# A change to a kernel

A Trainium2 kernel in raw Bass. Each change is traced through the code before it is run; then its result is given, and at the end why.

## The inputs

From the reference program:

~~~python
kernel_name = 'mk_xattn_ffn_d1_seqx_r4_953d0d'
~~~

The reference program's inputs, by name, type and shape:

~~~text
x: float32 [16, 256, 256]
fside_BxSxS_0: float32 [16, 256, 256]
ctx_1024: float32 [16, 256, 256]
L0_xattn_Wq: float32 [256, 256]
L0_xattn_bq: float32 [256]
L0_xattn_Wk: float32 [256, 256]
L0_xattn_bk: float32 [256]
L0_xattn_Wv: float32 [256, 256]
L0_xattn_bv: float32 [256]
L0_xattn_Wp: float32 [256, 256]
L0_xattn_bp: float32 [256]
L0_ffn_w_router: float32 [256, 8]
L0_ffn_w_gating: float32 [256, 8]
L0_ffn_w_gate: float32 [8, 256, 1024]
L0_ffn_w_up: float32 [8, 256, 1024]
L0_ffn_w_down: float32 [8, 1024, 256]
~~~

## The kernel

This version passes the check below. Parts that the changes do not touch are left out, as marked.

~~~python
from contextlib import ExitStack
import concourse.bass as bass
from concourse import mybir
ALU = mybir.AluOpType
ACT = mybir.ActivationFunctionType
AX = mybir.AxisListType
F32 = mybir.dt.float32
F32R = mybir.dt.float32r
# ... lines 9 to 15 stand in the diff
def kernel_body(nc, x, ctx1, ctx2, Wq, bq, Wk, bk, Wv, bv, Wp, bp, w_router, w_gating,
                              w_gate, w_up, w_down, out):
    B, N, D = x.shape
    E, _, F = w_gate.shape
    HD = 16
    H = D // HD
    QT = N // P
    KC = 4
    NK = KC * P
# ... lines 25 to 35 stand in the diff
    DVE_LOW = (1, 3, 5, 7)
    SCALE = float(HD) ** -0.5
    T = B * N
    assert (N, D, H, B) == (256, 256, 16, 16) and F == 1024 and E == 8
# ... lines 40 to 42 left out
    FC = 2
    UF = FC * P
    UPE = F // UF
    EXPERT = F // P
    GROUP = E * EXPERT
    FSTEPS = GROUPS * GROUP
    UNITS = FSTEPS // FC
    ADDS = (E - 1) * DC
    FTURNS = FSTEPS // STEPS
    START = GB * STEPS + 19
# ... lines 53 to 58 stand in the diff
    x_v, c1_v, c2_v = rows(x), rows(ctx1), rows(ctx2)
    out_v = out.rearrange("b (t p) d -> p (b t) d", p=P)
    x1_v = d_x1.rearrange("(t p) d -> p t d", p=P)
    with ExitStack() as ctx:
        def sem(name):
            return ctx.enter_context(nc.semaphore(name))
        def sb(name, shape, dt=F32):
            return ctx.enter_context(nc.sbuf_tensor(name, shape, dt))
        def pb(name, shape, dt=F32):
            return ctx.enter_context(nc.psum_tensor(name, shape, dt))
        with ExitStack() as early:
            def raw(name, shape, dt=F32):
                return early.enter_context(nc.sbuf_tensor(name, shape, dt))
            wraw = raw("wraw", [P, 4, DC, D])
            rraw = raw("rraw", [P, DC, 2 * E])
        Pt = [sb(f"Pt{i}", [P, 2 * N]) for i in range(RING)]
# ... lines 75 to 88 stand in the diff
        ve = sb("ve", [P, QT])
        rstd = sb("rstd", [P, QT])
        XN = sb("XN", [P, QT, D])
        X2 = sb("X2", [P, QT, D])
        C1 = sb("C1", [P, QT, D])
# ... lines 94 to 105 stand in the diff
        VS = sb("VS", [P, KC, H, VW], BF16)
        vres = sb("vres", [P, KC, 4 * HD])
        negmax = sb("negmax", [P, 2, 4])
        avs = sb("avs", [P, OCT, HD])
        rsum = sb("rsum", [P, OCT])
        ATT = sb("ATT", [P, QT, D])
        X1 = sb("X1", [P, QT, D])
# ... lines 113 to 127 left out
        cwT = sb("cwT", [E, N])
# ... lines 129 to 132 left out
        ps_m = pb("ps_m", [P, 512])
        ps_g, ps_u = ps_s[1], ps_t[1]
        stage_w = sb("stage_w", [P, 3, 2, UF])
        W = [dict(g=(sb(f"wg_hi{n}", [P, DC, UF], F32R), sb(f"wg_lo{n}", [P, DC, UF], F32R)),
# ... lines 137 to 147 left out
        class Count:
            def __init__(self, name, per):
                self.sem, self.per = sem(name), per
# ... lines 151 to 156 left out
        d_ps = sem("d_ps"); wout_done = sem("wout_done"); acc_done = sem("acc_done")
# ... lines 158 to 163 stand in the diff
        xr_in = Count("xr_in", 16); xb_done = Count("xb_done", 1)
        x1_out = Count("x1_out", 16); cw_out = Count("cw_out", 16)
        st_done = Count("st_done", 2); mv_done = Count("mv_done", 5); ve_done = Count("ve_done", 1)
# ... lines 167 to 178 stand in the diff
        t_ps = Count("t_ps", 32); exp_done = Count("exp_done", 32)
        lo_dve = Count("lo_dve", STEPS // OCT * len(DVE_LOW)); lo_pool = Count("lo_pool", STEPS - lo_dve.per)
        av_ps = Count("av_ps", 32)
        avs_done = Count("avs_done", 4); rsum_done = Count("rsum_done", 4); att_done = Count("att_done", 4)
# ... lines 183 to 186 left out
        x2T_ps = Count("x2T_ps", 1); x2T_h = Count("x2T_h", 1); x2T_l = Count("x2T_l", 1)
        lg_ps = Count("lg_ps", 1); lgs_done = Count("lgs_done", 1); lmax_done = Count("lmax_done", 1); ldif_done = Count("ldif_done", 1)
        lexp_done = Count("lexp_done", 2); lsum_done = Count("lsum_done", 1)
# ... lines 190 to 202 stand in the diff
                if (self.b + d) * count.per + nth > 0:
                    eng.wait_ge(count.sem, (self.b + d) * count.per + nth)
            def at(self, d):
# ... lines 206 to 209 left out
        def wait_for(eng, counter, nth):
            if nth > 0:
                eng.wait_ge(counter, nth)
# ... lines 213 to 237 stand in the diff
            if b == -1:
                present = [(FIRST_AT[name][k] if name in FIRST_AT else s, name, k, d) for s, name, k, d in present]
# ... lines 240 to 256 left out
        def score_bank(j):
            return ps_s[0] if j - AHEAD >= START else ps_s[j % 2]
# ... lines 259 to 290 left out
        def by_dve(i):
# ... lines 292 to 304 stand in the diff
        block = ctx.enter_context(nc.Block())
        @block.sync
# ... lines 307 to 313 stand in the diff
                        load_bias(2)
                    if n == 3:
                        eng.dma_start(VF[:, QT:KC, :], one(c2_v, Turn(-1), 1)).then_inc(c2_in.sem, 16)
# ... lines 317 to 319 left out
                eng.dma_start(rraw[:, :, 0:E], w_router.rearrange("(c p) n -> p c n", p=P)).then_inc(w_in[4], 16)
# ... lines 321 to 326 stand in the diff
                for step in range(STEPS):
# ... lines 328 to 347 left out
                    if step == 24 and turn.has(-1):
                        turn.wait(eng, cwT_done, -1, 1)
                        eng.dma_start(d_cw[:, bass.ds((turn.b - 1) * N, N)], cwT[:]).then_inc(cw_out.sem, 16)
                    f = turn.f(step)
# ... lines 352 to 357 stand in the diff
                        batch = turn.closed * GB + (step - 24) // 2
                        eng.wait_ge(y_done, batch + 1)
                        eng.dma_start(out_v[:, bass.ds(batch * QT, QT), :],
                                      yt[batch % GB][:].rearrange("p (t n) -> p t n", n=D)).then_inc(y_out[batch % GB], 16)
# ... lines 362 to 403 left out
        def _(pe):
# ... lines 405 to 407 left out
            def project(ps, col, width, a, t, w):
                n, last = 0, 3 * DC - 1
                for act, wt in passes(a, w):
                    for c in range(DC):
                        mm = pe.matmul(ps[:, col:col + width], act[:, c, t * P:(t + 1) * P], wt[:, c, :],
                                       start=(n == 0), stop=(n == last))
                        n += 1
                return mm
# ... lines 416 to 422 left out
            def transpose_in(ps, src):
                for c in range(DC):
                    for t in range(QT):
# ... lines 426 to 433 stand in the diff
                if name == "xT":
                    turn.wait(pe, xn_done, 1, QT)
                    transpose_in(ps, XN).then_inc(xT_ps.sem, 1)
                elif name == "cT":
                    turn.wait(pe, c1_in, 1, 16)
                    if turn.b == -1:
                        pe.wait_ge(ident_done, 2)
                    transpose_in(ps, C1).then_inc(cT_ps.sem, 1)
                elif name == "q":
                    turn.wait(pe, xT_h, 1, 1)
# ... lines 444 to 484 stand in the diff
                elif name == "o":
                    turn.wait(pe, aT_h, -1, 1)
                    turn.wait(pe, aT_l, -1, 1)
                    if turn.b == 1:
                        pe.wait_ge(w_low, 5)
                    for t in range(QT):
                        mm = project(ps, t * D, D, (zT_hi, zT_lo), t, (wp_hi, wp_lo))
                    mm.then_inc(o_ps.sem, 1)
                elif name == "y":
                    g = turn.closed
                    pe.wait_ge(acc_done, ADDS * (g + 1))
                    for t in range(QT):
                        for c in range(DC):
                            mm = pe.transpose(ps[:, t * D + c * P:t * D + (c + 1) * P], acc[:, c, k, t * P:(t + 1) * P], ident[:])
# ... lines 499 to 563 left out
            def body(turn):
                for step in range(STEPS):
# ... lines 566 to 575 left out
                    for i in range(first, first + 4) if turn.has(d) and first % 4 == 0 else ():
# ... lines 577 to 586 left out
                        for kc in range(KC):
                            slot = (i // 4 * KC + kc) % RING
                            col = (h % 2) * N + qt * P
                            hi = Pt[slot][:].bitcast(BF16)
                            pe.matmul(a, hi[:, 2 * col + 1:2 * (col + P):2], VS[:, kc, h, :],
                                      start=(kc == 0), stop=False)
                            mm = pe.matmul(a, Pt_lo[slot][:, col:col + P], VS[:, kc, h, :],
                                           start=False, stop=(kc == KC - 1))
                        mm.then_inc(av_ps.sem, 1)
                    name, k, d, one, freed = misc(turn, step)
                    if name:
                        do_misc(turn, name, k, d, one, freed)
# ... lines 599 to 610 stand in the diff
                        pair, kc = i // KC, i % KC
                        if kc == 0:
                            turn.wait(pe, qm_done, 0, 2 * pair + 2)
# ... lines 614 to 620 stand in the diff
        def _(act):
# ... lines 622 to 629 left out
            def weights_high(n, unit):
                act.wait_ge(fw_in[n], 16 * (unit + 1))
                counter, per = ((g_ps, FC), (u_ps, FC), (d_ps, DC * FC))[n]
# ... lines 633 to 643 left out
                high_of(0)
# ... lines 645 to 659 stand in the diff
                    if f == 0:
# ... lines 661 to 667 left out
                    if (turn.b, step) in EARLY_WEIGHTS:
# ... lines 669 to 691 stand in the diff
                        if step == at + 2 and turn.has(d):
                            turn.wait(act, v_r, d, o + 1)
                            act.activation(v_part(o, 1), v_rest(), ACT.Copy).then_inc(v_2.sem, 1)
                    if step == 18 and turn.has(-1):
# ... lines 696 to 698 left out
                        for g, scale in enumerate((1.0, GATE_SCALE)):
                            act.activation(lexp[:, :, g, :], ldif[:, :, g, :], ACT.Exp,
                                           scale=scale).then_inc(lexp_done.sem, 1)
                    name, k, d, one, _ = misc(turn, step)
                    ps = bank(one) if name else None
# ... lines 704 to 710 stand in the diff
                        turn.wait(act, used[0], d - 1, used[1])
                        if name == "x2T":
                            wait_for(act, u_ps, GROUP * ((turn.b - 1) // GB - 1))
                        if name == "aT" and turn.has(0):
                            turn.wait(act, q_ps, 0, 1)
# ... lines 716 to 741 stand in the diff
                        act.activation(cwT[:], ps[0:E, 0:N], ACT.Copy).then_inc(cwT_done.sem, 1)
                    if turn.has(0):
                        i = step
                        turn.wait(act, t_ps, 0, i + 1)
# ... lines 746 to 751 left out
        def _(dve):
            parts = [(wkv_hi[:, :, 0:D], wkv_lo[:, :, 0:D], wraw[:, 0]), (wkv_hi[:, :, D:2 * D], wkv_lo[:, :, D:2 * D], wraw[:, 1]),
                     (wq_hi[:], wq_lo[:], wraw[:, 2]), (wp_hi[:], wp_lo[:], wraw[:, 3]), (wr[:, :, 0, :], wr[:, :, 1, :], rraw[:])]
# ... lines 755 to 761 stand in the diff
                                         op0=ALU.add, op1=ALU.mult).then_inc(gate_done, 1)
# ... lines 763 to 769 left out
            def weigh_output(f, c):
# ... lines 771 to 775 left out
                if e == 0:
                    wait_for(dve, y_ps, GB * g)
                    part = acc[:, c].rearrange("p k n -> p (k n)")
# ... lines 779 to 834 left out
            def body(turn):
                for step in range(STEPS):
# ... lines 837 to 839 left out
                    if f is not None and f + 1 < FSTEPS:
                        gate_of(f + 1)
# ... lines 842 to 850 stand in the diff
                        norm_stats(turn, 2, 23, step, X, x_in, st, mv, ve, st_done, mv_done, ve_done, rstd_done)
                    d, i = item_at(step, 1 - BEHIND)
                    if turn.has(d) and i % OCT == OCT - 1:
# ... lines 854 to 879 left out
                    ps = bank(one) if name else None
# ... lines 881 to 887 stand in the diff
                        turn.wait(dve, used[0], d - 1, used[1])
                        dve.tensor_tensor(lo[:], ps[:].rearrange("p (c n) -> p c n", n=N), hi[:].bitcast(F32),
                                          ALU.subtract).then_inc(lo_c.sem, 1)
                    if name == "y":
# ... lines 892 to 914 stand in the diff
                        dve.tensor_tensor(X1[:], ps[:].rearrange("p (t n) -> p t n", n=D), X1[:],
                                          ALU.add).then_inc(x1_done.sem, 1)
# ... lines 917 to 920 left out
                    if name == "lg":
                        parts = ps[:, 0:QT * 4 * E].rearrange("p (t s e) -> p t s e", t=QT, s=2)
                        lg = lgs[:].rearrange("p t (g e) -> p t g e", g=2)
# ... lines 924 to 944 left out
                    if turn.has(d) and by_dve(i):
                        turn.wait(dve, exp_done, d, i + 1)
                        slot = i % RING
# ... lines 948 to 951 left out
        def _(pool):
            pool.memset(ident[:], 0.0).then_inc(ident_done, 1)
            pool.wait_ge(ident_done, 1)
            pool.affine_select(out=ident[:], in_=ident[:], compare_op=ALU.not_equal, fill=1.0, base=0,
# ... lines 956 to 964 stand in the diff
            def take_off(turn, d, o, s, src, part_done, res, res_done):
                turn.wait(pool, part_done, d, o + 1)
                pool.tensor_tensor(res, src, v_part(o, s), ALU.subtract).then_inc(res_done.sem, 1)
            def weights_low(n, unit):
                hi, lo = W[unit % 2]["gud"[n]]
# ... lines 970 to 987 left out
            def body(turn):
                for step in range(STEPS):
                    d, i = item_at(step, AHEAD - 1)
                    if turn.has(d) and i % 4 == 3:
# ... lines 992 to 1005 left out
                        pool.tensor_tensor(rest, nm, cols[:, :, :, 2 * HD], ALU.subtract).then_inc(mq_m.sem, 1)
                        turn.wait(pool, mq_m, d, 2 * pair + 2)
                        pool.tensor_tensor(cols[:, :, :, 2 * HD + 2], rest, cols[:, :, :, 2 * HD + 1],
                                           ALU.subtract).then_inc(mq_l.sem, 1)
# ... lines 1010 to 1016 stand in the diff
                        turn.wait(pool, x2_done, -2, QT)
# ... lines 1018 to 1023 left out
                    if turn.has(d) and not by_dve(i):
                        turn.wait(pool, exp_done, d, i + 1)
                        slot = i % RING
                        pool.tensor_tensor(Pt_lo[slot][:], Pt[slot][:], Pt[slot][:].bitcast(BF16)[:, 1::2],
                                           ALU.subtract).then_inc(lo_pool.sem, 1)
                    for o, at, d in v_at(turn):
                        if step == at and turn.has(d):
                            turn.wait(pool, v_3, d, o)
# ... lines 1032 to 1052 stand in the diff
                    if f is not None:
                        weights_ahead(f)
# ... lines 1055 to 1079 left out
~~~

## The check

Each version is built for the chip and then run in the instruction-level simulator with its race detector on. The run must end, and the outputs must be finite and agree with the reference within bounds. A version can fail by a data race, a semaphore race, a deadlock, NaN or inf, wrong values, a read of memory that it has not written, or a refusal by the build. The simulator fills memory that was never written with NaN and refuses most reads of bytes that still belong to an earlier tile.

## Change 1, to the kernel above

~~~diff
--- before.py
+++ after.py
@@ -9,7 +9,7 @@
 F16 = mybir.dt.float16
 BF16 = mybir.dt.bfloat16
 P = 128
-SLOTS = 4
+ROWS = 32
 LN_EPS = 1e-5
 CW_EPS = 1e-9
 GATE_SCALE = 10.0
@@ -25,11 +25,12 @@
     DC = D // P
     STEPS = H * QT
     AHEAD = 8
-    QRING = 4
     BEHIND = 5
     RING = 8
     PAIRS = H // 2
-    HS = SLOTS * HD
+    HS = 2 * ROWS
+    TOP = 3 * ROWS
+    GP = PAIRS // 2
     VW = 3 * HD + 1
     OCT = 8
     NOCT = STEPS // OCT
@@ -53,6 +54,8 @@
     CLOSED = START // STEPS + GB
     assert FTURNS == GB * GROUPS
     d_x1 = nc.dram_tensor("d_x1", [T, D], F32, kind="Internal").ap()
+    d_k = nc.dram_tensor("d_k", [B, 2, D, NK], F32, kind="Internal").ap()
+    d_q = nc.dram_tensor("d_q", [B, 2, D, N], F32, kind="Internal").ap()
     d_cw = nc.dram_tensor("d_cw", [E, T], F32, kind="Internal").ap()
     def rows(a):
         return a.rearrange("b (t p) d -> b p t d", p=P)
@@ -75,14 +78,14 @@
         Pt_lo = [sb(f"Pt_lo{i}", [P, 2 * N], F16) for i in range(RING)]
         ident = sb("ident", [P, P])
         zeros = sb("zeros", [P, 4, 16])
-        ident_r = sb("ident_r", [P, P], F32R)
         ident_b = sb("ident_b", [P, P], BF16)
         neg_half = sb("neg_half", [P, QT])
         wq_hi, wq_lo = sb("wq_hi", [P, DC, D], F32R), sb("wq_lo", [P, DC, D], F32R)
         wkv_hi, wkv_lo = sb("wkv_hi", [P, DC, 2 * D], F32R), sb("wkv_lo", [P, DC, 2 * D], F32R)
         wp_hi, wp_lo = sb("wp_hi", [P, DC, D], F32R), sb("wp_lo", [P, DC, D], F32R)
         wr = sb("wr", [P, DC, 2, 2 * E], F32R)
-        bias = sb("bias", [P, 4, D])
+        bias = sb("bias", [P, 2, D])
+        bT = sb("bT", [P, 2, DC])
         X = sb("X", [P, QT, D])
         st = sb("st", [P, QT, 6])
         mv = sb("mv", [P, QT, 6])
@@ -94,12 +97,11 @@
         xT_hi, xT_lo = sb("xT_hi", [P, DC, N], F32R), sb("xT_lo", [P, DC, N], F32R)
         zT_hi, zT_lo = xT_hi, xT_lo
         cT_hi, cT_lo = sb("cT_hi", [P, DC, N], F32R), sb("cT_lo", [P, DC, N], F32R)
-        QF = sb("QF", [P, QT, D])
-        KVM = sb("KVM", [P, QT + KC, D])
-        KF, VF = KVM[:, 0:QT, :], KVM[:, QT:QT + KC, :]
-        qstack = sb("qstack", [P, QT * H, SLOTS, HD], F32R)
-        kstack = sb("kstack", [P, KC * H, SLOTS, HD], F32R)
-        QTs = sb("QTs", [P, QRING, 2, N], F32R)
+        VF = sb("VF", [P, KC, D])
+        qT_hi, qT_lo = sb("qT_hi", [P, DC, N], F32R), sb("qT_lo", [P, DC, N], F32R)
+        kT_hi, kT_lo = sb("kT_hi", [P, DC, NK], F32R), sb("kT_lo", [P, DC, NK], F32R)
+        QTs = sb("QTs", [P, PAIRS, 2, N], F32R)
+        key_rows = sb("key_rows", [P, NK])
         mq = [sb(f"mq{i}", [P, QT, P], BF16) for i in range(2)]
         mrest = sb("mrest", [P, 4])
         KTs = sb("KTs", [P, PAIRS, NK], F32R)
@@ -158,6 +160,7 @@
         y_ps = sem("y_ps"); y_done = sem("y_done")
         x1t_in = [sem(f"x1t_in{k}") for k in range(GB)]; y_out = [sem(f"y_out{k}") for k in range(GB)]
         w_in = [sem(f"w_in{n}") for n in range(5)]; b_in = [sem(f"b_in{m}") for m in range(4)]; b_scaled = sem("b_scaled")
+        rows_in = sem("rows_in"); rows_clear = sem("rows_clear")
         ident_done = sem("ident_done"); const_ready = sem("const_ready")
         w_high = sem("w_high"); w_low = sem("w_low")
         x_in = Count("x_in", 16); c1_in = Count("c1_in", 16); c2_in = Count("c2_in", 16)
@@ -167,12 +170,13 @@
         rstd_done = Count("rstd_done", 1); xn_done = Count("xn_done", 2)
         xT_ps = Count("xT_ps", 1); xT_h = Count("xT_h", 1); xT_l = Count("xT_l", 1)
         cT_ps = Count("cT_ps", 1); cT_h = Count("cT_h", 1); cT_l = Count("cT_l", 1)
-        q_ps = Count("q_ps", 1); q_done = Count("q_done", 1)
-        kv_ps = Count("kv_ps", 2); kv_done = Count("kv_done", 2)
-        qs_h = Count("qs_h", 1); qs_l = Count("qs_l", 1)
-        ks_h = Count("ks_h", 1); ks_l = Count("ks_l", 1); ms_h = Count("ms_h", 1); ms_l = Count("ms_l", 1)
-        qT_ps = Count("qT_ps", 8); qT_done = Count("qT_done", 16)
-        kT_ps = Count("kT_ps", 8); kT_done = Count("kT_done", 8)
+        q_ps = Count("q_ps", 1); q_h = Count("q_h", 2); q_l = Count("q_l", 2)
+        k_ps = Count("k_ps", 1); k_h = Count("k_h", 2); k_l = Count("k_l", 2)
+        k_out = Count("k_out", 32); q_out = Count("q_out", 32)
+        m_ps = Count("m_ps", 1); m_h = Count("m_h", 1); m_l = Count("m_l", 1)
+        v_ps = Count("v_ps", 1); v_done = Count("v_done", 1)
+        k_in = [Count(f"k_in{g}", 16 * 3) for g in range(2)]
+        q_in = [Count(f"q_in{g}", 16 * 7) for g in range(2)]
         v_1 = Count("v_1", 4); v_r = Count("v_r", 4); v_2 = Count("v_2", 4); v_3 = Count("v_3", 4)
         s_ps = Count("s_ps", 32); max_done = Count("max_done", 32)
         mq_h = Count("mq_h", 8); mq_m = Count("mq_m", 16); mq_l = Count("mq_l", 8); qm_ps = Count("qm_ps", 8); qm_done = Count("qm_done", 16)
@@ -190,13 +194,12 @@
         cprod_done = Count("cprod_done", 1); csum_done = Count("csum_done", 2)
         cden_done = Count("cden_done", 1); crec_done = Count("crec_done", 1); cw_done = Count("cw_done", 1)
         cwT_ps = Count("cwT_ps", 1); cwT_done = Count("cwT_done", 1)
-        CONSTS = 9
+        CONSTS = 7
         LAST = (START + FSTEPS) // STEPS
         class Turn:
             def __init__(self, b):
                 self.b = b
                 self.closed = (b - CLOSED) // GB if b >= CLOSED and (b - CLOSED) % GB == 0 else None
-                self.qs_at, self.ks_at, self.ms_at = (10, 8, 5) if b == -1 else (18, 12, 13)
             def has(self, d):
                 return 0 <= self.b + d < B
             def wait(self, eng, count, d, nth):
@@ -213,25 +216,18 @@
         def turns(body):
             for b in range(-2, LAST + 1):
                 body(Turn(b))
-        ITEMS = [(0, "kT", 5, 0), (1, "kT", 6, 0), (2, "qq", 1, 0), (3, "cT", 0, 1), (4, "kT", 7, 0), (5, "aT", 0, -1),
-                 (6, "qq", 2, 0), (8, "o", 0, -1), (9, "kv", 0, 1), (10, "qq", 3, 0), (11, "kv", 1, 1), (13, "xT", 0, 1),
-                 (14, "qq", 4, 0), (15, "x2T", 0, -1), (16, "q", 0, 1), (17, "lg", 0, -1), (18, "qq", 5, 0), (19, "kT", 0, 1),
-                 (20, "kT", 1, 1), (21, "y", 0, 0), (22, "qq", 6, 0), (23, "cwT", 0, -1), (24, "y", 1, 0), (25, "kT", 2, 1),
-                 (26, "qq", 7, 0), (27, "kT", 3, 1), (28, "kT", 4, 1), (30, "qq", 0, 1)]
-        FIRST_AT = {"cT": (1,), "xT": (2,), "kv": (4, 6), "q": (9,)}
-        def q_ahead(k, d):
-            return (k + 2) % PAIRS, d + (k + 2) // PAIRS
+        ITEMS = [(1, "cT", 0, 1), (2, "qm", 1, 0), (4, "k", 0, 1), (5, "aT", 0, -1), (6, "qm", 2, 0), (8, "o", 0, -1),
+                 (9, "v", 0, 1), (10, "qm", 3, 0), (11, "xT", 0, 1), (12, "m", 0, 1), (13, "q", 0, 1), (14, "qm", 4, 0),
+                 (15, "x2T", 0, -1), (17, "lg", 0, -1), (18, "qm", 5, 0), (21, "y", 0, 0), (22, "qm", 6, 0),
+                 (23, "cwT", 0, -1), (24, "y", 1, 0), (26, "qm", 7, 0), (30, "qm", 0, 1)]
+        FIRST_AT = {"cT": (1,), "xT": (2,), "k": (4,), "m": (6,), "q": (7,), "v": (9,)}
         def released(b, name, k, d):
             turn = Turn(b)
             if name == "y":
                 return [] if turn.closed is None else [(y_done, turn.closed * GB + k + 1)]
-            if name == "qq":
-                ahead, da = q_ahead(k, d)
-                freed = [(d, qm_done, 2 * k + 2), (da, qT_done, 2 * ahead + 2)]
-                return [(count.sem, (b + at) * count.per + nth) for at, count, nth in freed if turn.has(at)]
-            count, nth = {"kT": (kT_done, k + 1), "kv": (kv_done, k + 1), "xT": (xT_l, 1), "cT": (cT_l, 1), "aT": (aT_l, 1),
-                          "x2T": (x2T_l, 1), "q": (q_done, 1), "o": (x1_done, 1), "lg": (ldif_done, 1),
-                          "cwT": (cwT_done, 1)}[name]
+            count, nth = {"qm": (qm_done, 2 * k + 2), "k": (k_l, 2), "m": (m_l, 1), "v": (v_done, 1), "xT": (xT_l, 1),
+                          "cT": (cT_l, 1), "aT": (aT_l, 1), "x2T": (x2T_l, 1), "q": (q_l, 2), "o": (x1_done, 1),
+                          "lg": (ldif_done, 1), "cwT": (cwT_done, 1)}[name]
             return [(count.sem, (b + d) * count.per + nth)] if turn.has(d) else []
         def items_of(b):
             present = [(s, name, k, d) for s, name, k, d in ITEMS if released(b, name, k, d)]
@@ -292,13 +288,6 @@
             return i % OCT in DVE_LOW
         def low_parts(i, dve):
             return sum(by_dve(j) == dve for j in range(i))
-        def slots(stack, t, a, b, step):
-            return stack[:, t * H:(t + QT) * H, a:b:step, :]
-        def heads_twice(flat):
-            v = flat.rearrange("p t (h d) -> p (t h) d", d=HD)
-            return v.unsqueeze(2).broadcast_to([P, QT * H, 2, HD])
-        def heads(flat):
-            return flat.rearrange("p t (h d) -> p (t h) d", d=HD)
         def raw_weights(n):
             w = stage_w[:, n]
             return w.rearrange("p c (k n) -> p (c k) n", n=D) if n == 2 else w
@@ -307,7 +296,12 @@
         def _(eng):
             def first_loads():
                 def load_bias(m):
-                    eng.dma_start(bias[:, m], (bq, bk, bv, bp)[m].rearrange("(o n) -> o n", o=1).broadcast_to([P, D])).then_inc(b_in[m], 16)
+                    if m < 2:
+                        for c in range(DC):
+                            eng.dma_start(bT[:, m, c:c + 1], (bq, bk)[m][bass.ds(c * P, P)].rearrange("(p o) -> p o", o=1)).then_inc(b_in[m], 16)
+                    else:
+                        eng.dma_start(bias[:, m - 2], (bv, bp)[m - 2].rearrange("(o n) -> o n", o=1)
+                                      .broadcast_to([P, D])).then_inc(b_in[m], 16)
                 for n, w in enumerate((Wk, Wv, Wq, Wp)):
                     if n == 2:
                         load_bias(1)
@@ -321,6 +315,35 @@
                 eng.dma_start(rraw[:, :, E:2 * E], w_gating.rearrange("(c p) n -> p c n", p=P)).then_inc(w_in[4], 16)
                 for n in range(3):
                     load_weights(n, 0)
+                eng.wait_ge(const_ready, CONSTS)
+                eng.dma_start(KTs[TOP:P].bitcast(F32), key_rows[TOP:P].unsqueeze(1).broadcast_to([ROWS, PAIRS, NK])).then_inc(rows_in, 16)
+            def store_keys(turn, d):
+                turn.wait(eng, k_l, d, 2)
+                turn.wait(eng, m_l, d, 1)
+                for n, part in enumerate((kT_hi, kT_lo)):
+                    eng.dma_start(d_k[turn.b + d, n].rearrange("(c p) n -> p c n", p=P), part[:].bitcast(F32)).then_inc(k_out.sem, 16)
+            def store_queries(turn, d):
+                turn.wait(eng, q_l, d, 2)
+                for n, part in enumerate((qT_hi, qT_lo)):
+                    eng.dma_start(d_q[turn.b + d, n].rearrange("(c p) n -> p c n", p=P), part[:].bitcast(F32)).then_inc(q_out.sem, 16)
+            def place_keys(turn, d, g):
+                turn.wait(eng, k_out, d, 32)
+                turn.wait(eng, t_ps, d - 1, 2 * OCT * (g + 1))
+                for slot, part in enumerate((0, 1, 0)):
+                    eng.dma_start(KTs[slot * ROWS:(slot + 1) * ROWS, g * GP:(g + 1) * GP, :].bitcast(F32),
+                                  d_k[turn.b + d, part, bass.ds(g * P, P)].rearrange("(a r) n -> r a n", r=ROWS)).then_inc(k_in[g].sem, 16)
+            def place_queries(turn, d, g):
+                turn.wait(eng, q_out, d, 32)
+                turn.wait(eng, t_ps, d - 1, 2 * OCT * (g + 1))
+                if turn.b == -1:
+                    eng.wait_ge(const_ready, CONSTS)
+                pairs = slice(g * GP, (g + 1) * GP)
+                for slot, part in enumerate((0, 0, 1)):
+                    src = d_q[turn.b + d, part, bass.ds(g * P, P)].rearrange("(a h r) n -> h r a n", h=2, r=HD)
+                    for h in range(2):
+                        r = slot * ROWS + h * HD
+                        eng.dma_start(QTs[r:r + HD, pairs, h, :].bitcast(F32), src[h]).then_inc(q_in[g].sem, 16)
+                eng.dma_start(QTs[TOP:TOP + 3, pairs].bitcast(F32), QTs[TOP + 3:TOP + 6, pairs].bitcast(F32)).then_inc(q_in[g].sem, 16)
             def one(v, turn, d):
                 return v[turn.at(d)].rearrange("o p t d -> p (o t) d")
             def body(turn):
@@ -352,6 +375,19 @@
                     if f is not None:
                         weights_ahead(f)
                         combine_ahead(f)
+                    first = turn.b == -1
+                    if turn.has(1) and step == (10 if first else 14):
+                        store_keys(turn, 1)
+                    if turn.has(1) and step == (10 if first else 15):
+                        store_queries(turn, 1)
+                    if turn.has(1) and step == (11 if first else 17):
+                        place_keys(turn, 1, 0)
+                    if turn.has(1) and step == (11 if first else 19):
+                        place_queries(turn, 1, 0)
+                    if turn.has(0) and step == 1:
+                        place_keys(turn, 0, 1)
+                    if turn.has(0) and step == 3:
+                        place_queries(turn, 0, 1)
                     if step in (10, 12) and turn.closed is not None:
                         load_residual(turn.closed, (step - 10) // 2)
                     if step in (24, 26) and turn.closed is not None:
@@ -426,8 +462,16 @@
                         mm = pe.transpose(ps[:, c * N + t * P:c * N + (t + 1) * P],
                                           src[:, t, c * P:(c + 1) * P], ident[:])
                 return mm
-            def stack_block(stack, t, pair):
-                return stack[:, t * H + 2 * pair:t * H + 2 * pair + 2].rearrange("p h s d -> p (h s d)")
+            def project_across(ps, col, a, w):
+                (act, act_lo), (wt, wt_lo) = a, w
+                for m in range(DC):
+                    n, last = 0, 3 * DC - 1
+                    for tok, half in ((act, wt), (act, wt_lo), (act_lo, wt)):
+                        for c in range(DC):
+                            mm = pe.matmul(ps[:, m * N:(m + 1) * N], half[:, c, col + m * P:col + (m + 1) * P], tok[:, c, :],
+                                           start=(n == 0), stop=(n == last))
+                            n += 1
+                return mm
             def do_misc(turn, name, k, d, one, freed):
                 ps = bank(one)
                 wait_all(pe, freed)
@@ -444,41 +488,31 @@
                     turn.wait(pe, xT_l, 1, 1)
                     if turn.b == -1:
                         pe.wait_ge(w_low, 3)
-                    for t in range(QT):
-                        mm = project(ps, t * D, D, (xT_hi, xT_lo), t, (wq_hi, wq_lo))
-                    mm.then_inc(q_ps.sem, 1)
-                elif name == "kv":
+                    project_across(ps, 0, (xT_hi, xT_lo), (wq_hi, wq_lo)).then_inc(q_ps.sem, 1)
+                elif name == "k":
+                    turn.wait(pe, cT_h, 1, 1)
+                    turn.wait(pe, cT_l, 1, 1)
+                    if turn.b == -1:
+                        pe.wait_ge(w_low, 1)
+                    project_across(ps, 0, (cT_hi, cT_lo), (wkv_hi, wkv_lo)).then_inc(k_ps.sem, 1)
+                elif name == "m":
+                    turn.wait(pe, c2_in, 1, 16)
+                    transpose_in(ps, VF[:, QT:KC, :]).then_inc(m_ps.sem, 1)
+                elif name == "v":
                     turn.wait(pe, cT_h, 1, 1)
                     turn.wait(pe, cT_l, 1, 1)
                     if turn.b == -1:
                         pe.wait_ge(w_low, 2)
-                    project(ps, 0, 2 * D, (cT_hi, cT_lo), k, (wkv_hi, wkv_lo)).then_inc(kv_ps.sem, 1)
-                elif name == "kT":
+                    for t in range(QT):
+                        mm = project(ps, t * D, D, (cT_hi, cT_lo), t, (wkv_hi[:, :, D:2 * D], wkv_lo[:, :, D:2 * D]))
+                    mm.then_inc(v_ps.sem, 1)
+                elif name == "qm":
                     if turn.b == -1:
-                        pe.wait_ge(ident_done, 4)
-                        pe.wait_ge(const_ready, CONSTS)
-                    if k == 0:
-                        for count in (ks_h, ks_l, ms_h, ms_l):
-                            turn.wait(pe, count, 1, 1)
-                    for t in range(KC):
-                        mm = pe.transpose(ps[:, t * P:(t + 1) * P].bitcast(F32R), stack_block(kstack, t, k),
-                                          ident_r[:])
-                    mm.then_inc(kT_ps.sem, 1)
-                elif name == "qq":
-                    if turn.has(d):
-                        turn.wait(pe, mq_l, d, k + 1)
-                        for t in range(QT):
-                            mm = pe.matmul(ps[:, t * P:(t + 1) * P], mq[k % 2][:, t, :], ident_b[:], start=True, stop=True)
-                        mm.then_inc(qm_ps.sem, 1)
-                    pair, da = q_ahead(k, d)
-                    if turn.has(da):
-                        if pair == 0:
-                            turn.wait(pe, qs_h, da, 1)
-                            turn.wait(pe, qs_l, da, 1)
-                        for t in range(QT):
-                            mm = pe.transpose(ps[:, N + t * P:N + (t + 1) * P].bitcast(F32R),
-                                              stack_block(qstack, t, pair), ident_r[:])
-                        mm.then_inc(qT_ps.sem, 1)
+                        pe.wait_ge(ident_done, 3)
+                    turn.wait(pe, mq_l, d, k + 1)
+                    for t in range(QT):
+                        mm = pe.matmul(ps[:, t * P:(t + 1) * P], mq[k % 2][:, t, :], ident_b[:], start=True, stop=True)
+                    mm.then_inc(qm_ps.sem, 1)
                 elif name == "aT":
                     turn.wait(pe, att_done, -1, NOCT)
                     transpose_in(ps, ATT).then_inc(aT_ps.sem, 1)
@@ -599,12 +633,15 @@
                     d, i = item_at(step, AHEAD)
                     if turn.has(d):
                         h, qt = i // QT, i % QT
-                        if i % 4 == 0:
-                            turn.wait(pe, kT_done, d, h // 2 + 1)
-                            turn.wait(pe, qT_done, d, 2 * (h // 2) + 2)
+                        if i % (4 * GP) == 0:
+                            g = i // (4 * GP)
+                            if turn.b + d == 0:
+                                pe.wait_ge(rows_in, 16)
+                            turn.wait(pe, k_in[g], d, k_in[g].per)
+                            turn.wait(pe, q_in[g], d, q_in[g].per)
                         j = (turn.b + d) * STEPS + i
                         wait_scores_read(pe, j)
-                        pe.matmul(score_bank(j)[:], QTs[:, h // 2 % QRING, h % 2, qt * P:(qt + 1) * P],
+                        pe.matmul(score_bank(j)[:], QTs[:, h // 2, h % 2, qt * P:(qt + 1) * P],
                                   KTs[:, h // 2, :], start=True, stop=True).then_inc(s_ps.sem, 1)
                     if turn.has(0):
                         i = step
@@ -614,7 +651,7 @@
                         j = turn.b * STEPS + i
                         wait_keys_read(pe, j)
                         pe.matmul(key_bank(j)[:], KTs[:, pair, kc * P:(kc + 1) * P],
-                                  QTs[:, pair % QRING].rearrange("p h n -> p (h n)"),
+                                  QTs[:, pair].rearrange("p h n -> p (h n)"),
                                   start=True, stop=True).then_inc(t_ps.sem, 1)
             turns(body)
         @block.scalar
@@ -645,15 +682,11 @@
             parts = [(wkv_hi[:, :, 0:D], wraw[:, 0]), (wkv_hi[:, :, D:2 * D], wraw[:, 1]), (wq_hi[:], wraw[:, 2]),
                      (wp_hi[:], wraw[:, 3]), (wr[:, :, 0, :], rraw[:])]
             act.wait_ge(ident_done, 2)
-            act.activation(ident_r[:], ident[:], ACT.Copy).then_inc(ident_done, 1)
             act.activation(ident_b[:], ident[:], ACT.Copy).then_inc(ident_done, 1)
-            act.wait_ge(const_ready, 2)
-            act.activation(QTs[:].rearrange("p r h n -> p (r h n)"), zeros[:, 0, 0:1].broadcast_to([P, QRING * 2 * N]),
-                           ACT.Copy).then_inc(const_ready, 1)
             def split_high(n):
                 hi, raw = parts[n]
                 act.wait_ge(w_in[n], 32 if n == 4 else 16)
-                act.activation(hi, raw, ACT.Copy).then_inc(w_high, 1)
+                act.activation(hi, raw, ACT.Copy, scale=SCALE if n == 2 else 1.0).then_inc(w_high, 1)
             def body(turn):
                 for step in range(STEPS):
                     f = turn.f(step)
@@ -669,23 +702,10 @@
                         weights_high(*EARLY_WEIGHTS[turn.b, step])
                     for n in HIGH_AT.get((turn.b, step), ()):
                         split_high(n)
-                    if step == turn.qs_at and turn.has(1):
-                        turn.wait(act, q_done, 1, 1)
-                        turn.wait(act, qT_ps, 0, PAIRS)
-                        act.activation(slots(qstack, 0, 0, 2, 1), heads_twice(QF[:]), ACT.Copy).then_inc(qs_h.sem, 1)
-                    if step == turn.ks_at and turn.has(1):
-                        turn.wait(act, kv_done, 1, QT)
-                        turn.wait(act, kT_ps, 0, PAIRS)
-                        act.activation(slots(kstack, 0, 0, 4, 3), heads_twice(KF), ACT.Copy).then_inc(ks_h.sem, 1)
-                    if step == turn.ms_at and turn.has(1):
-                        turn.wait(act, c2_in, 1, 16)
-                        turn.wait(act, kT_ps, 0, PAIRS)
-                        act.activation(slots(kstack, QT, 0, 4, 3), heads_twice(VF[:, QT:KC, :]),
-                                       ACT.Copy).then_inc(ms_h.sem, 1)
                     for o, at, d in v_at(turn):
                         if step == at and turn.has(d):
                             if o == 0:
-                                turn.wait(act, kv_done, d, QT)
+                                turn.wait(act, v_done, d, 1)
                                 turn.wait(act, c2_in, d, 16)
                             turn.wait(act, av_ps, d - 1, OCT * (o + 1))
                             act.activation(v_part(o, 0), v_source(o), ACT.Copy).then_inc(v_1.sem, 1)
@@ -704,7 +724,7 @@
                     if name in ("xT", "cT", "aT", "x2T"):
                         d, full, hi, out_c, used = {
                             "xT": (1, xT_ps, xT_hi, xT_h, (q_ps, 1)),
-                            "cT": (1, cT_ps, cT_hi, cT_h, (kv_ps, QT)),
+                            "cT": (1, cT_ps, cT_hi, cT_h, (v_ps, 1)),
                             "aT": (-1, aT_ps, zT_hi, aT_h, (o_ps, 1)),
                             "x2T": (-1, x2T_ps, tokens(turn.b - 1)[0], x2T_h, (lg_ps, 1))}[name]
                         turn.wait(act, full, d, 1)
@@ -716,26 +736,24 @@
                         if name == "xT" and turn.has(-1):
                             turn.wait(act, o_ps, -1, 1)
                         act.activation(hi[:], ps[:].rearrange("p (c n) -> p c n", n=N), ACT.Copy).then_inc(out_c.sem, 1)
-                    if name == "kT":
-                        turn.wait(act, kT_ps, d, k + 1)
-                        turn.wait(act, t_ps, d - 1, 4 * k + 4)
-                        act.activation(KTs[:, k, :], ps[:], ACT.Copy).then_inc(kT_done.sem, 1)
-                    if name == "qq":
-                        pair, da = q_ahead(k, d)
+                    if name in ("k", "q"):
+                        full, hi, out_c, b_at, used = {"k": (k_ps, kT_hi, k_h, 1, k_out), "q": (q_ps, qT_hi, q_h, 0, q_out)}[name]
                         if turn.b == -1:
-                            act.wait_ge(const_ready, CONSTS)
-                        if turn.has(da):
-                            turn.wait(act, qT_ps, da, pair + 1)
-                        if turn.has(d):
-                            turn.wait(act, qm_ps, d, k + 1)
-                            for h in range(2):
-                                top = slice(HS * h + 2 * HD, HS * h + 2 * HD + 3)
-                                act.activation(QTs[top, k % QRING, h, :], ps[top, 0:N], ACT.Copy).then_inc(qm_done.sem, 1)
-                        if turn.has(da):
-                            turn.wait(act, t_ps, da, KC * (pair - QRING + 1))
-                            for h in range(2):
-                                r = slice(HS * h, HS * h + HS)
-                                act.activation(QTs[r, pair % QRING, h, :], ps[r, N:2 * N], ACT.Copy).then_inc(qT_done.sem, 1)
+                            act.wait_ge(*((b_in[1], 32) if name == "k" else (b_scaled, 1)))
+                        turn.wait(act, full, 1, 1)
+                        turn.wait(act, used, 0, 32)
+                        for m in range(DC):
+                            act.activation(hi[:, m, 0:N], ps[:, m * N:(m + 1) * N], ACT.Identity,
+                                           bias=bT[:, b_at, m:m + 1]).then_inc(out_c.sem, 1)
+                    if name == "m":
+                        turn.wait(act, m_ps, 1, 1)
+                        turn.wait(act, k_out, 0, 32)
+                        act.activation(kT_hi[:, :, N:NK], ps[:].rearrange("p (c n) -> p c n", n=N), ACT.Copy).then_inc(m_h.sem, 1)
+                    if name == "qm":
+                        turn.wait(act, qm_ps, d, k + 1)
+                        for h in range(2):
+                            act.activation(QTs[TOP:TOP + 3, k, h, :], ps[HS * h + ROWS:HS * h + ROWS + 3, 0:N],
+                                           ACT.Copy).then_inc(qm_done.sem, 1)
                     if name == "cwT":
                         turn.wait(act, cwT_ps, -1, 1)
                         turn.wait(act, cw_out, -2, 16)
@@ -755,7 +773,8 @@
             def split_low(n):
                 hi, lo, raw = parts[n]
                 dve.wait_ge(w_high, n + 1)
-                dve.tensor_tensor(lo, raw, hi.bitcast(F32), ALU.subtract).then_inc(w_low, 1)
+                dve.scalar_tensor_tensor(out=lo, in0=raw, scalar=SCALE if n == 2 else 1.0, in1=hi.bitcast(F32),
+                                         op0=ALU.mult, op1=ALU.subtract).then_inc(w_low, 1)
             def gate_of(f):
                 dve.wait_ge(tanh_done, f + 1)
                 dve.scalar_tensor_tensor(out=hf[:], in0=hf[:], scalar=1.0, in1=ps_g[:],
@@ -842,9 +861,12 @@
                         hidden_of(f + 1)
                     for n in LOW_AT.get((turn.b, step), ()):
                         split_low(n)
-                    if turn.b == -1 and step == 8:
-                        dve.wait_ge(b_in[0], 16)
-                        dve.tensor_scalar(bias[:, 0], bias[:, 0], SCALE, None, ALU.mult).then_inc(b_scaled, 1)
+                    if turn.b == -2 and step == 0:
+                        dve.wait_ge(rows_clear, 1)
+                        dve.memset(key_rows[TOP:TOP + 3, :], 1.0).then_inc(const_ready, 1)
+                    if turn.b == -1 and step == 4:
+                        dve.wait_ge(b_in[0], 32)
+                        dve.tensor_scalar(bT[:, 0], bT[:, 0], SCALE, None, ALU.mult).then_inc(b_scaled, 1)
                     if turn.has(-1):
                         norm_stats(turn, -1, 9, step, X1, x1_done, st2, mv2, ve2, st2_done, mv2_done, ve2_done, rstd2_done)
                     if turn.has(2):
@@ -881,7 +903,7 @@
                     if name in ("xT", "cT", "aT", "x2T"):
                         d, hi, lo, hi_c, lo_c, used = {
                             "xT": (1, xT_hi, xT_lo, xT_h, xT_l, (q_ps, 1)),
-                            "cT": (1, cT_hi, cT_lo, cT_h, cT_l, (kv_ps, QT)),
+                            "cT": (1, cT_hi, cT_lo, cT_h, cT_l, (v_ps, 1)),
                             "aT": (-1, zT_hi, zT_lo, aT_h, aT_l, (o_ps, 1)),
                             "x2T": (-1, *tokens(turn.b - 1), x2T_h, x2T_l, (lg_ps, 1))}[name]
                         turn.wait(dve, hi_c, d, 1)
@@ -892,23 +914,29 @@
                         dve.wait_ge(y_ps, turn.closed * GB + k + 1)
                         dve.wait_ge(x1t_in[k], 16 * (turn.closed + 1))
                         dve.tensor_tensor(yt[k][:], ps[:], yt[k][:], ALU.add).then_inc(y_done, 1)
-                    if name == "kv":
-                        turn.wait(dve, kv_ps, 1, k + 1)
-                        if k == 0:
-                            turn.wait(dve, ks_l, 0, 1)
-                            turn.wait(dve, v_3, 0, NOCT)
-                            if turn.b == -1:
-                                dve.wait_ge(b_in[1], 16)
-                                dve.wait_ge(b_in[2], 16)
-                        dve.tensor_tensor(KVM[:, k:k + QT + 1:QT, :], ps[:].rearrange("p (s n) -> p s n", n=D), bias[:, 1:3, :],
-                                          ALU.add).then_inc(kv_done.sem, 1)
-                    if name == "q":
-                        turn.wait(dve, q_ps, 1, 1)
-                        turn.wait(dve, qs_l, 0, 1)
-                        dve.wait_ge(b_scaled, 1)
-                        dve.scalar_tensor_tensor(out=QF[:], in0=ps[:].rearrange("p (t n) -> p t n", n=D), scalar=SCALE,
-                                                 in1=bias[:, 0:1, :].broadcast_to([P, QT, D]),
-                                                 op0=ALU.mult, op1=ALU.add).then_inc(q_done.sem, 1)
+                    if name in ("k", "q"):
+                        hi, lo, hi_c, lo_c, b_at, used = {"k": (kT_hi, kT_lo, k_h, k_l, 1, k_out),
+                                                          "q": (qT_hi, qT_lo, q_h, q_l, 0, q_out)}[name]
+                        if turn.b == -1:
+                            dve.wait_ge(*((b_in[1], 32) if name == "k" else (b_scaled, 1)))
+                        turn.wait(dve, used, 0, 32)
+                        turn.wait(dve, hi_c, 1, DC)
+                        for m in range(DC):
+                            dve.scalar_tensor_tensor(out=lo[:, m, 0:N], in0=ps[:, m * N:(m + 1) * N], scalar=bT[:, b_at, m:m + 1],
+                                                     in1=hi[:, m, 0:N].bitcast(F32), op0=ALU.add,
+                                                     op1=ALU.subtract).then_inc(lo_c.sem, 1)
+                    if name == "m":
+                        turn.wait(dve, m_h, 1, 1)
+                        turn.wait(dve, k_out, 0, 32)
+                        dve.tensor_tensor(kT_lo[:, :, N:NK], ps[:].rearrange("p (c n) -> p c n", n=N),
+                                          kT_hi[:, :, N:NK].bitcast(F32), ALU.subtract).then_inc(m_l.sem, 1)
+                    if name == "v":
+                        turn.wait(dve, v_ps, 1, 1)
+                        turn.wait(dve, v_3, 0, NOCT)
+                        if turn.b == -1:
+                            dve.wait_ge(b_in[2], 16)
+                        dve.tensor_tensor(VF[:, 0:QT, :], ps[:].rearrange("p (t n) -> p t n", n=D),
+                                          bias[:, 0:1, :].broadcast_to([P, QT, D]), ALU.add).then_inc(v_done.sem, 1)
                     if name == "o":
                         turn.wait(dve, o_ps, -1, 1)
                         turn.wait(dve, xb_done, -1, 1)
@@ -956,9 +984,8 @@
                                pattern=[[-1, P]], channel_multiplier=1).then_inc(ident_done, 1)
             pool.memset(neg_half[:], -0.5).then_inc(const_ready, 1)
             pool.memset(zeros[:], 0.0).then_inc(const_ready, 1)
-            pool.memset(kstack[:, :, 2, 3:HD].bitcast(F32), 0.0).then_inc(const_ready, 1)
-            pool.memset(kstack[:, :, 2, 0:3].bitcast(F32), 1.0).then_inc(const_ready, 1)
-            pool.memset(qstack[:, :, 2, :].bitcast(F32), 0.0).then_inc(const_ready, 1)
+            pool.memset(key_rows[:], 0.0).then_inc(rows_clear, 1)
+            pool.memset(QTs[:].bitcast(F32), 0.0).then_inc(const_ready, 1)
             pool.memset(VS[:, :, :, 3 * HD:VW], 1.0).then_inc(const_ready, 1)
             for m in mq:
                 pool.memset(m[:], 0.0).then_inc(const_ready, 1)
@@ -1010,7 +1037,7 @@
                     if step == 4 and turn.has(-1):
                         turn.wait(pool, xr_in, -1, 16)
                         pool.wait_ge(b_in[3], 16)
-                        pool.tensor_tensor(X1[:], X1[:], bias[:, 3:4, :].broadcast_to([P, QT, D]),
+                        pool.tensor_tensor(X1[:], X1[:], bias[:, 1:2, :].broadcast_to([P, QT, D]),
                                            ALU.add).then_inc(xb_done.sem, 1)
                     if step == 12 and turn.has(-1):
                         turn.wait(pool, ve2_done, -1, 1)
@@ -1032,21 +1059,6 @@
                             take_off(turn, d, o, 0, v_source(o), v_1, v_rest(), v_r)
                         if step == at + 2 and turn.has(d):
                             take_off(turn, d, o, 1, v_rest(), v_2, v_part(o, 2), v_3)
-                    if step == turn.qs_at and turn.has(1):
-                        turn.wait(pool, qs_h, 1, 1)
-                        pool.tensor_tensor(slots(qstack, 0, 3, 4, 1)[:, :, 0, :], heads(QF[:]),
-                                           slots(qstack, 0, 0, 1, 1)[:, :, 0, :].bitcast(F32),
-                                           ALU.subtract).then_inc(qs_l.sem, 1)
-                    if step == turn.ks_at and turn.has(1):
-                        turn.wait(pool, ks_h, 1, 1)
-                        pool.tensor_tensor(slots(kstack, 0, 1, 2, 1)[:, :, 0, :], heads(KF),
-                                           slots(kstack, 0, 0, 1, 1)[:, :, 0, :].bitcast(F32),
-                                           ALU.subtract).then_inc(ks_l.sem, 1)
-                    if step == turn.ms_at and turn.has(1):
-                        turn.wait(pool, ms_h, 1, 1)
-                        pool.tensor_tensor(slots(kstack, QT, 1, 2, 1)[:, :, 0, :], heads(VF[:, QT:KC, :]),
-                                           slots(kstack, QT, 0, 1, 1)[:, :, 0, :].bitcast(F32),
-                                           ALU.subtract).then_inc(ms_l.sem, 1)
                     f = turn.f(step)
                     if (turn.b, step) in EARLY_WEIGHTS:
                         weights_low(*EARLY_WEIGHTS[turn.b, step])
~~~

### Trace

1. The diff in order.
- Constants: `ROWS = 32`, `HS` still 64, `TOP = 96`, `GP = 4`; `QRING` goes. New DRAM `d_k`, `d_q`.
- SBUF: `ident_r`, `QF`, `KVM`, `qstack`, `kstack` go. `VF`, `qT_*`, `kT_*`, full `QTs`, `key_rows`, `bT` come.
- Semaphores: `rows_in`, `rows_clear`, `q_h/q_l`, `k_h/k_l`, `k_out/q_out`, `m_*`, `v_*`, `k_in[g]`, `q_in[g]`; `CONSTS` 9 to 7.
- Misc schedule: `kT`, `kv`, `qq` become `k`, `m`, `v`, `qm`; `released` follows.
- Sync: bias columns, constant key rows, stores and placements through DRAM.
- PE: `project_across`; score and key matmuls index `QTs` by pair.
- ACT, DVE, Pool: new splits with bias; stack work removed; weight scaling moved into `split_high/low`.

2. Space. Removed per partition: 512 + 2048 + 6144 + 8192 + 16384 + 2048 (bias halves) = 35328 bytes. Added: `VF` 4096, `qT` 4096, `kT` 8192, `QTs` +8192, `key_rows` 2048, `bT` 16 = 26640. The total shrinks.

3. `CONSTS`: `neg_half`, `zeros`, `QTs`, `VS`, two `mq` on Pool make 6; the DVE memset of `key_rows[TOP:TOP+3]` makes 7. Does Sync's `eng.wait_ge(const_ready, CONSTS)` in `first_loads` hang? The DVE memset is at turn -2 step 0, needs only `rows_clear`, which Pool raises without waiting for Sync. Closed. `ident_done` is now 1, 2, then `ident_b` 3; `qm` waits 3.

4. Bias loads. `b_in[0]` and `b_in[1]` receive two DMAs of 16, and every printed wait is 32. `b_in[2]`, `b_in[3]` get one each, waited at 16. `b_scaled` is raised on DVE at turn -1 step 4; `q` first runs at step 7.

5. `project_across` arithmetic. For m = 0, 1: output `ps[:, m*256:(m+1)*256]`, stationary `half[:, c, col+m*128:...]`, moving `tok[:, c, :]`, giving features by tokens. Six matmuls per group. The second group's `start` clears the bank's bits, but group 0 is complete, and the Trainium skill's PSUM page says only bits are cleared, not data. `Wq` is part 2, so `scale=SCALE` on hi and `raw*SCALE - hi` on lo match; `bq` is scaled too. `SCALE` is 0.25.

6. `k`/`q` evacuation. ACT writes hi = ps + bias with two increments; DVE waits `hi_c` at DC = 2, then writes (ps + bias) - hi. The reads of one bank are ordered, with one PSUM tensor input per DVE instruction. `released` names `k_l` 2 and `q_l` 2, the last readers. Buffer reuse: both engines wait `used` at `(b+0)*32+32`; at b = -1 it is 0 and skipped, at b = 0 it is 32, both stores of batch 0. `m` waits `k_out` likewise on each writer.

7. Placement layout. Feature index is pair*32 + h*16 + r. `"(a r) n -> r a n"` with r = 32 gives 4 pairs to `KTs[slot*32:...]`; `"(a h r) n -> h r a n"` gives `src[h]` [16, 4, 256], matching `QTs[r:r+HD, pairs, h, :]`. Key slots hi, lo, hi meet query slots hi, hi, lo: the three wanted products. Unwritten halves stay zero from the memset. Rows 96 to 98 have key ones, 99 to 127 zeros. Every row of `KTs` is written before reading, since PE waits `rows_in`, `k_in`, `q_in`.

8. Counts: `place_keys` issues 3 DMAs, per = 48. `place_queries` issues 6 plus the zeroing one, 7, per = 112. `k_out`, `q_out`: 2 DMAs, 32. PE waits whole counts. Can two turns' DMAs mix on `k_in[g]`? The next placement waits `t_ps` of the previous batch at 16 or 32, and those matmuls follow PE's wait on the earlier `k_in[g]`. No.

9. Overwrites. Group g holds pairs 4g to 4g+3, items 16g to 16g+15; `2*OCT*(g+1)` is 16 or 32, so all key and score matmuls of that group are finished; the Trainium skill's TensorE page says matmuls complete in program order. Can the zeroing DMA into rows 96 to 98 hit a new maximum? ACT's `qm` copy waits `qm_ps`, which follows `mq_l`, maxima, and scores gated by `q_in[g]`. Thus zeroing precedes it. Its source rows 99 to 101 have no later writer.

10. The `qm` copy: `ps[HS*h+32 : +3]` starts at partitions 32 and 96, output at 96. Rows agree with `cols[..., 2*HD]` (2*HD = 32, and HS is unchanged). Pair k: `qm` at step 4k-2, key matmul at 4k, waiting `qm_done` 2k+2.

11. Removed waits. PE no longer waits `const_ready` itself, yet it reads `VS` ones and `mq`. Sync waits 7 before placing queries at turn -1, and PE waits `q_in[0]` before the first score, so the memsets are ordered through that chain.

12. `VF`. DVE's `v` waits `v_3` of the previous batch at NOCT before overwriting. May the next `c2` load overwrite rows PE still transposes for `m`? The load's wait is in left-out lines. At turn -1 `m` (6) precedes `v` (9) on PE, so `v_done` covers it. Later `v` (9) precedes `m` (12); `v_1` of octet 3 waits `av_ps` of the previous batch at 32, issued in the next turn's early steps, after `m` on PE. Any wait on final `v_3` covers `m`.

13. Shared `xT`/`zT`: aT 5, o 8, xT 11, q 13; the waits on `o_ps` and `q_ps` stand. `cT` reuse waits `v_ps`, issued after `k`.

14. Does Sync block others for ever? Regular turns: store at 14 waits `m_l` (12), store at 15 waits q (13), placement at 17 waits item 15's `t_ps`, group 1 at 1 waits step 31 before; scores need group 0 at 24 and group 1 at 8. Each wait points at least two steps back. First turn: k 4, m 6, q 7, stores at 10, placements at 11.

15. Among the dependences that move earlier: `q` at turn -1 step 7 (formerly 9) waits `w_low` 3. `LOW_AT` is left out; a split of part 2 after step 7 would stall DVE behind `q_l`. Nothing printed shows that.

16. Forecast: no printed line fails. The riskiest new access is the zeroing DMA on `QTs[TOP:TOP+3]`, closed by `t_ps` before it and `q_in[g]` after it. The residual doubt is the unseen `LOW_AT` and the Sync load positions; a pass is expected.

Verdict before the run: it passes the check (chance of passing: 73 in 100).

### Result

The version passed the check.

## Why change 1 passed

A near version failed with a data race:

~~~text
PsumBankConflict: PSUM bank conflict (core 0): DVE READ(ps_m) and the earlier Activation READ(ps_m) both use PSUM bank 7, partitions 0-31, and nothing orders them: the earlier instruction is Activation instruction #8 and engine DVE is only synchronized with Activation instructions through #7.
Prior Instruction I-23379 : ACT Activation out=[dt.float32r@kT_hi_set+512:[[1024, 128], [1, 256]]] in=[dt.float32@ps_m_set+256:[[512, 128], [1, 256]], dt.float32@bT_set+3:[[4, 128], [1, 1]], 1, 0] func=ActivationFunctionType.Identity  update:S[k_h]++1
[cut]
~~~

From that version to this one:

~~~diff
--- before.py
+++ after.py
@@ -921,6 +921,6 @@
                             dve.wait_ge(*((b_in[1], 32) if name == "k" else (b_scaled, 1)))
                         turn.wait(dve, used, 0, 32)
+                        turn.wait(dve, hi_c, 1, DC)
                         for m in range(DC):
-                            turn.wait(dve, hi_c, 1, m + 1)
                             dve.scalar_tensor_tensor(out=lo[:, m, 0:N], in0=ps[:, m * N:(m + 1) * N], scalar=bT[:, b_at, m:m + 1],
                                                      in1=hi[:, m, 0:N].bitcast(F32), op0=ALU.add,
~~~

The new `k` and `q` evacuation could most easily break where two engines read one PSUM bank. ACT reads `ps[:, m * N:(m + 1) * N]` for m = 0 and 1, each with `.then_inc(out_c.sem, 1)`; DVE then reads the same two halves of `ps_m`. The tensor is [P, 512] in F32, 2 KiB per partition, so both halves are one bank. `turn.wait(dve, hi_c, 1, DC)` stands before DVE's loop and asks for both increments (DC = 2), so no ACT read is open when DVE starts.

The near version waited `m + 1` inside the loop. Its first wait needed only ACT's m = 0. The message names the earlier ACT instruction: output `kT_hi_set+512`, input `ps_m_set+256`, bias `bT_set+3`, which is `k` with m = 1. It says DVE is synchronized through #7 and this is #8. The DVE instruction is not named in full; likely it is the m = 0 read of columns 0 to 255. The columns are disjoint and both accesses are reads, yet they conflict.

The rule is in the message and agrees with the Trainium skill's PSUM page: two engines may not access one bank and quadrant at once, reads against reads included. That page measured such collisions on trn2; this kernel on a chip is not run.

The trace in hindsight. Step 6 decided it: "DVE waits `hi_c` at DC = 2", hence "The reads of one bank are ordered". It named the one bank but did not say that a wait per half would fail, and step 16 ranked the zeroing DMA as riskiest instead.

Step 15 is false in "would stall DVE behind `q_l`": DVE itself raises `q_l`; it would block at `hi_c`, which is `q_h`, since ACT waits `q_ps` and PE waits `w_low` 3.

The sums 35328 and 26640, the counts 48, 112 and 7, and the placement steps recount correctly.

Steps 12 and 15 rest partly on left-out lines, the later `c2` load and `LOW_AT`. The pass settles both doubts for the simulator.

To carry over. When an evacuation is split into column halves of one PSUM bank across ACT and DVE, check that the second engine waits for all of the first engine's reads of that bank before its first access, not just the matching half.
